# A change to a kernel

A Trainium2 kernel in raw Bass. Each change is traced through the code before it is run; then its result is given, and at the end why.

## The inputs

From the reference program:

~~~python
kernel_name = 'mk_conv_attn_hybrid_d2_conv_nhwc768_r4_8cf580'
~~~

The reference program's inputs, by name, type and shape:

~~~text
x: float32 [4, 16, 16, 192]
L0_conv_in_proj_w: float32 [192, 192]
L0_conv_conv_w: float32 [96, 1, 3, 3]
L0_conv_conv_b: float32 [96]
L0_conv_x_proj_w: float32 [4, 44, 96]
L0_conv_dt_projs_w: float32 [4, 96, 12]
L0_conv_dt_projs_b: float32 [4, 96]
L0_conv_A_logs: float32 [384, 16]
L0_conv_Ds: float32 [384]
L0_conv_out_norm_g: float32 [96]
L0_conv_out_norm_b: float32 [96]
L0_conv_out_proj_w: float32 [192, 96]
L1_attn_w_qkv: float32 [576, 192]
L1_attn_b_qkv: float32 [576]
L1_attn_w_proj: float32 [192, 192]
L1_attn_b_proj: float32 [192]
L1_attn_projection: float32 [64, 16]
L1_ffn_Wq: float32 [192, 192]
L1_ffn_bq: float32 [192]
L1_ffn_Wk: float32 [192, 192]
L1_ffn_bk: float32 [192]
L1_ffn_Wv: float32 [192, 192]
L1_ffn_bv: float32 [192]
L1_ffn_Wr: float32 [192, 12]
L1_ffn_br: float32 [12]
L1_ffn_Wo: float32 [192, 192]
L1_ffn_bo: float32 [192]
L1_ffn_ln_g: float32 [192]
L1_ffn_ln_b: float32 [192]
~~~

## The kernel

This version passes the check below. Parts that the changes do not touch are left out, as marked.

~~~python
from contextlib import ExitStack
import concourse.bass as bass
from concourse import mybir
F32 = mybir.dt.float32
BF16 = mybir.dt.bfloat16
ALU = mybir.AluOpType
ACT = mybir.ActivationFunctionType
AX_X = mybir.AxisListType.X
P = 128
IMAGES, SIDE, CH = 4, 16, 192
L = SIDE * SIDE
HALVES = 2
IMG = IMAGES // HALVES
TOK = IMG * L
TILES = TOK // P
CK = CH // 2
DI, NS, RANK, DIRS = 96, 16, 12, 4
GRP = P // NS
UNITS = DI // GRP
# ... lines 20 to 22 left out
XROWS = RANK + 2 * NS
GN_SIZE = CH // 32
HEADS, HD, FEAT, TOPK = 12, 16, 64, 6
HPC = CK // HD
PAIRS = HEADS // 2
# ... lines 28 to 41 left out
PRE_INP = 2
PRE_HI = (2, 3)
PRE_REST = (4, 5)
PRE_MID = (5, 6)
PRE_LO = (6, 7)
PRE_B = 6
PRE_C = 8
# ... lines 49 to 56 stand in the diff
SLOT_COUNT = SCANS * UNITS
FINAL_RING = 8
ATTN_STEPS = (["yT", "yn", "gT", "o", "tn", "tT", "q0", "q1", "q2", "kv00", "kv01", "kv10", "kv11", "cx", "at", "aT",
               "p", "un", "hT", "lg", "cr"])
FFN_STEPS = ["wqk", "wv", "fq", "fk", "fv"] + [f"h{j}" for j in range(TOPK + 2)] + ["cT", "fo", "rn"]
WEIGHT_STEPS = (["w_out", "w_pbd"] + [f"w_qk{i}{rc}{c}" for i in range(2) for rc in range(2) for c in range(2)]
                + ["w_v", "w_proj", "w_f0", "w_f1", "w_f2"])
# ... lines 64 to 69 stand in the diff
            if 0 <= i - late < len(steps)]
def side_work():
    beside = [[] for _ in range(SLOT_COUNT)]
    for at, step in ((1, "xh"), (3, "conv0"), (4, "conv1"), (6, "silu"), (8, "z")):
# ... lines 74 to 93 stand in the diff
    if step in NO_PRODUCT:
        return []
    if step in WEIGHT_STEPS:
        return [step]
    if step[0] == "h" and step[1:].isdigit():
        j = int(step[1:])
        return [f"pt{n}{j - 1}"] * (0 < j <= TOPK) + [f"pv{n}{j - 2}"] * (j > 1) + [f"s{n}{j}"] * (j < TOPK)
    return [f"{step}_{n}"]
def preparing(u, at):
    n = (u - at) // UNITS + 1
    if u == 0 and at < 0:
        return 1
    return n if (u - at) % UNITS == 0 and 1 <= n < SCANS and (at >= 0 or n > 1) else None
def ring_plan():
    beside, rest = side_work()
    names = ["w_in", "w_xp", "w_dt", "w_fold", "w_alog", "gm", "gv", "xh_0", "z_0", "d0", "B0", "C0"]
    for u in range(SLOT_COUNT):
        if preparing(u, PRE_RAW):
            names.append(f"d{preparing(u, PRE_RAW)}")
        for item in beside[u]:
            names += products(*item)
        for part, at in (("B", PRE_B), ("C", PRE_C)):
            if preparing(u, at):
                names.append(f"{part}{preparing(u, at)}")
    early = len(names)
    for item in rest:
        names += products(*item)
    plan, held = {}, [0] * FINAL_RING
    for i, name in enumerate(names):
        at = i % RING if i < early else (i - early) % FINAL_RING
        plan[name] = (i, at, held[at])
        held[at] += 1
    return plan
def hybrid_kernel(nc, x, in_proj_w, conv_w, conv_b, x_proj_w, dt_w, dt_b, A_logs, Ds, norm_g, norm_b, out_proj_w,
# ... lines 128 to 131 left out
    with ExitStack() as ctx:
        ctx.enter_context(nc.allow_non_contiguous_dma(reason="small parameter vectors"))
        def sb(name, shape, dt=F32):
            return ctx.enter_context(nc.sbuf_tensor(name, shape, dt))
        def shared(name, *tenants):
            def words(shape, dt):
                n = 1
                for d in shape[1:]:
                    n *= d
                return n * (2 if dt == BF16 else 4) // 4
            room = sb(name, [P, max(sum(words(*t) for t in tenant) for tenant in tenants)])
            views = []
            for tenant in tenants:
                at = 0
                for shape, dt in tenant:
                    ap = room[0:shape[0], at:at + words(shape, dt)]
                    at += words(shape, dt)
                    if dt == BF16:
                        ap = ap.bitcast(BF16)
                    dims = "abcde"[:len(shape) - 1]
                    if len(dims) > 1:
                        ap = ap.rearrange(f"p ({' '.join(dims)}) -> p {' '.join(dims)}",
                                          **{d: shape[1 + i] for i, d in enumerate(dims)})
                    views.append(ap)
            return views
        def sem(name):
            return ctx.enter_context(nc.semaphore(name))
        step_bc = [ctx.enter_context(nc.psum_tensor(f"step_bc{i}", [P, TOK], F32)) for i in range(2)]
        inp_bc = [ctx.enter_context(nc.psum_tensor(f"inp_bc{i}", [P, TOK], F32)) for i in range(2)]
        y_acc = ctx.enter_context(nc.psum_tensor("y_acc", [P, TOK], F32))
        banks = [ctx.enter_context(nc.psum_tensor(f"ring{i}", [P, TOK], F32)) for i in range(RING)]
        banks += step_bc + inp_bc + [y_acc]
        def bank(name):
            return banks[ring[name][1]]
        x_tok = sb("x_tok", [P, HALVES * TILES, CH])
        opw = sb("opw", [CK, 2, DI])
        cw = sb("cw", [DI, 9])
        cb = sb("cb", [DI, 2])
        dtb = sb("dtb", [DI, DIRS])
        dsk = sb("dsk", [DI, DIRS])
        gb = sb("gb", [P, 4, CH])
        proj = sb("proj", [FEAT, HD])
        wr = sb("wr", [CK + 1, 2, HEADS])
        wo = sb("wo", [CK, 2, CH])
        ident = sb("ident", [P, P])
        avg6 = sb("avg6", [CK, CK])
        band = sb("band", [P, 2 * DI - GRP])
        spread = sb("spread", [DI, PER_CHUNK, P], BF16)
        dmatch = sb("dmatch", [CK, HD])
        tri = sb("tri", [1, HEADS, HEADS])
        slot_no = sb("slot_no", [CK, TOPK])
        neg_half = sb("neg_half", [P, 8])
        a_log = sb("a_log", [P, DIRS * UNITS])
        a_neg = sb("a_neg", [P, DIRS * UNITS])
        outT = sb("outT", [DI, CH])
        dsum = sb("dsum", [DI, 1])
        qw = sb("qw", [CK + 1, 2, HEADS * FEAT])
        kvw = sb("kvw", [CK + 1, 2, 2, HPC * FEAT + CK])
        pjT = sb("pjT", [CK + 1, 2, CH])
# ... lines 191 to 199 stand in the diff
                                                        ([DIRS * UNITS, P], F32)], [([P, TILES, DI], F32)],
                                             [([P, TILES, CH], F32)])
        sg, gT = shared("room_i", [([DI, TOK], F32)], [([DI, TOK], F32)])
        prob, probT = ([sb(f"{name}{i}", [P, 2, 2, L]) for i in range(IMG)] for name in ("prob", "probT"))
        fq = [sb("fq0", [P, 2, L])]
        fk = [sb(f"fk{i}", [P, 2, L]) for i in range(IMG)]
        fv, cx = ([sb(f"{name}{i}", [P, 2, CK]) for i in range(IMG)] for name in ("fv", "cx"))
        wsv = [sb(f"wsv{i}", [CK + 1, 2, CK]) for i in range(IMG)]
        wos = [sb(f"wos{i}", [CK + 1, CH]) for i in range(IMG)]
        xpad, wsel1 = shared("room_w", [([DI, IMG, SIDE + 2, SIDE + 2], F32)], [([CK + 1, 2, 2, TOPK * 2 * HD], F32)])
        wsel = [sb("wsel0", [CK + 1, 2, 2, TOPK * 2 * HD]), wsel1]
        pbd, cT0 = shared("room_j", [([CK, HPC * FEAT], F32)], [([CK + 1, L], F32)])
        cT = [cT0, sb("cT1", [CK + 1, L])]
        stack = sb("stack", [DI, 2, CHUNKS, 2 * TOK], BF16)
        b_rep = sb("b_rep", [P, 2, TOK])
        c_rep = sb("c_rep", [P, 2, TOK])
        pre_w = sb("pre_w", [DI, DIRS, DI + 2 * P])
        spl = sb("spl", [DI, TOK])
        spe = sb("spe", [DI, TOK])
        sps = sb("sps", [DI, TOK])
        step2 = sb("step2", [DI, 2, TOK])
        hi = sb("hi", [DI, 2, TOK], BF16)
        mid = sb("mid", [DI, 2, TOK], BF16)
        lo = sb("lo", [DI, 2, TOK], BF16)
        sel_m = sb("sel_m", [CK, IMG, 2, TOPK, HD])
        sel_u = sb("sel_u", [CK, IMG, 2, TOPK, HD])
        (xs_room,) = shared("room_g", [([P, HALVES, DIRS, TOK], F32)])
        xs = xs_room[0:DI]
        later = xs_room[:, 0, 1:DIRS, :].rearrange("p k t -> p (k t)")
        fq.append(xs_room[:, 0, 0, :].rearrange("p (c l) -> p c l", c=2))
        n = TILES * CH
        ao = later[:, 0:n].rearrange("p (t c) -> p t c", t=TILES)
        res = later[:, n:2 * n].rearrange("p (t c) -> p t c", t=TILES)
        conv_out = [acc[:, b * (SIDE + 2):b * (SIDE + 2) + SIDE, :].rearrange("p y x -> p (y x)") for b in range(IMG)]
        gst = sb("gst", [CK, 2 * IMAGES, 6])
        gmv = sb("gmv", [CK, 2 * IMAGES, 2])
        gdv = sb("gdv", [CK, 2 * IMAGES])
        gmean = sb("gmean", [CK, 2 * IMAGES])
        gva = sb("gva", [CK, 2 * IMAGES])
        gve = sb("gve", [CK, 2 * IMAGES])
        gsq = sb("gsq", [CK, 2 * IMAGES])
        grs = sb("grs", [CK, 2 * IMAGES])
        gbi = sb("gbi", [CK, 2 * IMAGES])
        z = sb("z", [P, HALVES, TILES, DI])
        decay = sb("decay", [P, SLOTS, IMG, L])
        state = drive = sb("state", [P, STATE_SLOTS, TOK])
        outp = sb("outp", [P, SLOTS, TOK])
        y_sum = sb("y_sum", [DI, TOK])
        mst = sb("mst", [P, 4, TILES, 6])
        mv = sb("mv", [P, 4, TILES, 2])
        rs = sb("rs", [P, 4, TILES])
        tT = sb("tT", [CK + 1, 2, TOK])
        aT = hT = tT
        v1 = sb("v1", [P, TILES, HEADS, HD + 1])
        cbd = sb("cbd", [P, IMG, PAIRS, 2 * (HD + 1)])
        arec = sb("arec", [P, TILES, HEADS])
        rin = sb("rin", [CK + 1, 2, IMG])
        lg = sb("lg", [1, IMG, HEADS])
        rank = sb("rank", [1, IMG, HEADS])
        val = sb("val", [1, IMG, 3, HEADS])
        msum = sb("msum", [1, IMG, HEADS])
        col = sb("col", [CK, 3, 2, IMG])
        hot = sb("hot", [CK, 2, 2, IMG, TOPK])
        nmax = [sb(f"nmax{i}", [P, 2, 2]) for i in range(2)]
        nmaxs = [sb(f"nmaxs{i}", [P, 2, 2]) for i in range(2)]
        psum_row = [sb(f"psum_row{i}", [P, 2, 2]) for i in range(2)]
        prec = [sb(f"prec{i}", [P, 2, 2]) for i in range(2)]
        gn_banks = [step_bc[0], step_bc[1], inp_bc[0], inp_bc[1]]
        S = {n: sem("s_" + n) for n in (
            "w_in w_xp w_alog w_small w_gb w_qkv w_proj w_ffn w_wo w_bo zeroed const const2 ones ident filled repl small neg_a "
# ... lines 270 to 276 stand in the diff
        S["x"] = [sem(f"s_x{h}") for h in range(HALVES)]
        for n in ("key", "prob_max", "prob_bias", "prob", "prob_rec"):
            S[n] = [sem(f"s_{n}{i}") for i in range(2)]
        free = [sem(f"s_free{i}") for i in range(FINAL_RING)]
        beside, rest = side_work()
        def fetched(eng, name):
            eng.wait_ge(S["filled"], ring[name][0] + 1)
        def reuse(eng, name):
            _, at, held = ring[name]
            if held:
                eng.wait_ge(free[at], held)
# ... lines 288 to 295 left out
        def _(sp):
            for h in range(HALVES):
                sp.dma_start(x_tok[:, h * TILES:(h + 1) * TILES, :], x_d[:, h * TILES:(h + 1) * TILES, :]).then_inc(S["x"][h], 16)
            sp.dma_start(inw[:], in_proj_w.rearrange("(o p) c -> p o c", p=DI)).then_inc(S["w_in"], 16)
            sp.dma_start(xpw[:], x_proj_w.rearrange("k r c -> r k c")).then_inc(S["w_xp"], 16)
            sp.dma_start(dtw[:], dt_w.rearrange("k c r -> c k r")).then_inc(S["w_xp"], 16)
            sp.dma_start(alog[:], A_logs.rearrange("(g c) n -> g (c n)", c=GRP)).then_inc(S["w_alog"], 16)
            sp.dma_start(cw[:], conv_w.rearrange("c a y x -> c (a y x)")).then_inc(S["w_small"], 16)
            sp.dma_start(cb[:, 0:1], conv_b.rearrange("(c a) -> c a", a=1)).then_inc(S["w_small"], 16)
            sp.dma_start(dtb[:], dt_b.rearrange("k c -> c k")).then_inc(S["w_small"], 16)
            sp.dma_start(dsk[:], Ds.rearrange("(k c) -> c k", c=DI)).then_inc(S["w_small"], 16)
            sp.dma_start(opw[:], out_proj_w.rearrange("(o p) c -> p o c", p=CK)).then_inc(S["w_in"], 16)
            for i, v in enumerate((norm_g, norm_b)):
                sp.dma_start(gb[:, i, 0:DI], v.rearrange("(a c) -> a c", a=1).to_broadcast([P, DI])).then_inc(S["w_gb"], 16)
            for i, v in enumerate((ln_g, ln_b)):
                sp.dma_start(gb[:, 2 + i, :], v.rearrange("(a c) -> a c", a=1).to_broadcast([P, CH])).then_inc(S["w_gb"], 16)
            sp.dma_start(qkvw[:, :, 0:CH], w_qkv.rearrange("(o p) c -> p o c", p=CK)).then_inc(S["w_qkv"], 16)
            sp.dma_start(qkvw[:, :, CH], b_qkv.rearrange("(o p) -> p o", p=CK)).then_inc(S["w_qkv"], 16)
            sp.dma_start(proj[:], projection).then_inc(S["w_qkv"], 16)
            sp.dma_start(pjw[:, :, 0:CH], w_proj.rearrange("(o p) c -> p o c", p=CK)).then_inc(S["w_proj"], 16)
            sp.dma_start(pjw[:, :, CH], b_proj.rearrange("(o p) -> p o", p=CK)).then_inc(S["w_proj"], 16)
            for i, (w, b) in enumerate(((Wq, bq), (Wk, bk), (Wv, bv))):
                sp.dma_start(fw[:, i, :, :], w.rearrange("(o p) c -> p o c", p=CK)).then_inc(S["w_ffn"], 16)
                sp.dma_start(fT[:, i, :, CH], b.rearrange("(o p) -> p o", p=CK)).then_inc(S["w_ffn"], 16)
            sp.dma_start(wr[0:CK, :, :], Wr.rearrange("(o p) c -> p o c", p=CK)).then_inc(S["w_wo"], 16)
            sp.dma_start(wr[CK:CK + 1, 1, :], br.rearrange("(a c) -> a c", a=1)).then_inc(S["w_wo"], 16)
            sp.dma_start(wo[:], Wo.rearrange("(o p) c -> p o c", p=CK)).then_inc(S["w_wo"], 16)
            for i in range(IMG):
                sp.dma_start(wos[i][CK:CK + 1, :], bo.rearrange("(a c) -> a c", a=1)).then_inc(S["w_bo"], 16)
            for n in range(SCANS):
                if n >= 2:
                    sp.wait_ge(S["bc_inp"], UNITS * (n - 1))
                for part, (src, s) in enumerate(((hi, "hi"), (mid, "mid"), (lo, "lo"))):
                    sp.wait_ge(S[s], 2 * (n + 1))
                    for j in range(CHUNKS):
                        sp.dma_start(stack[CHUNK * part:CHUNK * (part + 1), n % 2, j, :],
                                     src[CHUNK * j:CHUNK * (j + 1), :, :]).then_inc(S["stack"], 16)
            for n in range(IMAGES):
                h, b = n // IMG, n % IMG
                sp.wait_ge(S["fin"], n + 1)
                sp.dma_start(out_d[:, 2 * n:2 * n + 2, :], res[:, 2 * b:2 * b + 2, :]).then_inc(S["outd"][b], 16)
            for b in range(IMG):
                sp.wait_ge(S["outd"][b], 16 * HALVES)
        @block.gpsimd
        def _(pool):
# ... lines 341 to 343 left out
            g.memset(pmask[:], 1.0).then_inc(S["zeroed"], 1)
# ... lines 345 to 347 left out
            g.memset(tri[:], 1.0).then_inc(S["zeroed"], 1)
# ... lines 349 to 369 left out
            def inv_sqrt(dst, src, ready, count, done):
                pool.wait_ge(S[ready], count)
                g.tensor_tensor(dst, src, neg_half[0:dst.shape[0], 0:dst.shape[1]], ALU.pow).then_inc(S[done], 1)
# ... lines 373 to 388 left out
            def orders(h):
                pool.wait_ge(S["xs0"], IMG * (h + 1))
                grid = xs[:, h, 0, :].rearrange("p (b y x) -> p b x y", b=IMG, x=SIDE)
                rows = xs[:, h, 0, :].rearrange("p (b l) -> p b l", b=IMG)
# ... lines 393 to 395 left out
                g.tensor_copy(xs[:, h, 2, :].rearrange("p (b l) -> p b l", b=IMG), rows[:, :, ::-1]).then_inc(S["xs"], 1)
# ... lines 397 to 399 left out
            def series(n):
# ... lines 401 to 403 left out
                g.tensor_scalar(sps[:], spe[:], -0.5, 1.0, ALU.mult, ALU.add).then_inc(S["sp_t"], 1)
                pool.wait_ge(S["sp_t"], n + 1)
                g.tensor_tensor(sps[:], sps[:], spe[:], ALU.mult).then_inc(S["sp_s"], 1)
# ... lines 407 to 409 left out
            def weigh(u):
# ... lines 411 to 416 left out
                g.tensor_tensor(outp[:, u % SLOTS, :], state[:, u % STATE_SLOTS, :], c_rep[:, n % 2, :],
                                ALU.mult).then_inc(S["outp"], 1)
            def side(step, n):
# ... lines 420 to 426 left out
                if step == "yn":
                    pool.wait_ge(S["norm_y"], 3 * (n + 1))
                    g.tensor_tensor(yn[:, ts, :], yn[:, ts, :], z[:, h, ts, :], ALU.mult).then_inc(S["gate"], 1)
                if step == "cr":
                    taken(pool, f"cr_{n}")
                    if n >= IMG:
                        pool.wait_ge(S["sel"], 4 * (n - 1))
                    for i in range(2):
                        for u, w in ((0, 1), (1, 2)):
                            g.tensor_scalar(hot[:, u, i, b, :], slot_no[:], col[:, 0, i, b:b + 1], col[:, w, i, b:b + 1],
                                            ALU.is_equal, ALU.mult).then_inc(S["hot"], 1)
                    pool.wait_ge(S["hot"], 4 * (n + 1))
                    if n >= IMG:
                        fetched(pool, f"wv_{n - IMG}")
                    for i in range(2):
                        g.tensor_tensor(sel_m[:, b, i, :, :], dmatch[:].unsqueeze(1).to_broadcast([CK, TOPK, HD]),
                                        hot[:, 0, i, b, :].unsqueeze(2).to_broadcast([CK, TOPK, HD]), ALU.mult).then_inc(S["sel"], 1)
                        g.tensor_tensor(sel_u[:, b, i, :, :], dmatch[:].unsqueeze(1).to_broadcast([CK, TOPK, HD]),
                                        hot[:, 1, i, b, :].unsqueeze(2).to_broadcast([CK, TOPK, HD]), ALU.mult).then_inc(S["sel"], 1)
                if step == "rn":
                    pool.wait_ge(S["norm_r"], 4 * (n + 1))
                    g.tensor_tensor(res[:, ts, :], res[:, ts, :], x_tok[:, 2 * n:2 * n + 2, :], ALU.add).then_inc(S["fin"], 1)
# ... lines 449 to 468 left out
        def _(act):
# ... lines 470 to 477 left out
            src = bank("w_xp")[0:DI, 0:DIRS * XROWS].rearrange("p (k r) -> p k r", k=DIRS)
# ... lines 479 to 493 left out
            def front(step, h):
# ... lines 495 to 500 left out
                if step == "z":
                    src = bank(f"z_{h}")[:, 0:TILES * DI].rearrange("p (t c) -> p t c", t=TILES)
                    fetched(act, f"z_{h}")
                    a.copy(z[:, h, :, :], src).then_inc(S["z_kept"], 1)
                    if h:
                        act.wait_ge(S["gate_s"], h)
                    a.activation(ze[:], src, ACT.Exp, scale=-1.0).then_inc(freed(f"z_{h}"), 1)
# ... lines 508 to 526 left out
            def weights(step):
                if step == "w_out":
                    evac("w_out", (outT[:], bank("w_out")[0:DI, 0:CH]))
                elif step[:4] == "w_qk":
                    i, rc, c = (int(d) for d in step[4:])
                    rows, n = CK + c, HPC * FEAT
# ... lines 533 to 541 left out
            def pre_raw(n):
# ... lines 543 to 545 left out
                a.activation(step2[:, 0, :], bank(f"d{n}")[0:DI, :], ACT.Identity,
                             bias=dtb[:, n % DIRS:n % DIRS + 1]).then_inc(freed(f"d{n}"), 1)
# ... lines 548 to 554 left out
            def pre_bc(n, which):
                name, dst, gone = (f"B{n}", b_rep, "drive") if which == "B" else (f"C{n}", c_rep, "outp")
                fetched(act, name)
                if n >= 2:
                    act.wait_ge(S[gone], UNITS * (n - 1))
                a.copy(dst[:, n % 2, :], bank(name)[:, :]).then_inc(freed(name), 1)
# ... lines 561 to 565 left out
            def pre_mid(n, i):
                act.wait_ge(S["rest"], 2 * n + i + 1)
# ... lines 568 to 593 left out
            def side(step, n):
# ... lines 595 to 608 left out
                elif step == "hT":
                    fetched(act, name)
                    for c in range(2):
                        a.activation(hT[0:CK, c, img], bank(name)[0:CK, c * L:(c + 1) * L], ACT.Copy,
                                     accum_out=rin[0:CK, c, b:b + 1]).then_inc(S["router_in"] if c == 0 else freed(name), 1)
                elif step[:2] == "kv":
# ... lines 615 to 617 left out
                    a.copy(v1[:, t, j * HPC:(j + 1) * HPC, 0:HD],
                           bank(name)[:, HPC * FEAT:HPC * FEAT + CK].rearrange("p (h d) -> p h d", d=HD)).then_inc(freed(name), 1)
                elif step == "cx":
                    fetched(act, name)
                    src = bank(name)[:, 0:PAIRS * 2 * (HD + 1)].rearrange("p (i d) -> p i d", i=PAIRS)
                    a.copy(cbd[0:FEAT, b, :, 0:HD + 1], src[0:FEAT, :, 0:HD + 1]).then_inc(S["ctx_lo"], 1)
                    a.copy(cbd[FEAT:P, b, :, HD + 1:], src[FEAT:P, :, HD + 1:]).then_inc(freed(name), 1)
                elif step == "wqk":
# ... lines 626 to 628 left out
                    src = bank(name)[:, 0:4 * CK].rearrange("p (i c j d) -> p i c j d", i=2, c=2, j=TOPK)
                    evac(name, *[(wsel[p][0:CK + c, i, c, :].rearrange("p (j d) -> p j d", j=TOPK)[:, :, 0:HD],
                                  src[0:CK + c, i, c, :, :]) for i in range(2) for c in range(2)])
                elif step == "wv":
                    src = bank(name)
# ... lines 634 to 682 left out
        def _(dve):
            v = nc.vector
            v.memset(decay[:], 0.0).then_inc(S["ones"], 1)
            v.memset(tT[CK:CK + 1, :, :], 1.0).then_inc(S["ones"], 1)
# ... lines 687 to 691 left out
            for i in range(4):
                h, c = i // 2, i % 2
                dve.wait_ge(S["gn_turned"], i + 1)
                for b in range(IMG):
                    v.bn_stats(gst[:, c * IMAGES + h * IMG + b, :], gn_banks[i][0:CK, b * L:(b + 1) * L]).then_inc(S["gn_stats"], 1)
# ... lines 697 to 700 left out
            v.tensor_scalar(a_log[:], bank("w_alog")[:, 0:DIRS * UNITS], LOG_MAX, None, ALU.min).then_inc(freed("w_alog"), 1)
            fetched(dve, "gm")
            dve.wait_ge(S["gn_stats"], 16)
            v.tensor_copy(gmean[:], bank("gm")[0:CK, 0:8]).then_inc(freed("gm"), 1)
# ... lines 705 to 707 left out
            v.tensor_tensor(gsq[:], gdv[:], gdv[:], ALU.mult).then_inc(S["gn_dev"], 1)
            dve.wait_ge(S["gn_dev"], 2)
            v.tensor_tensor(gva[:], gsq[:], gmv[:, :, 1], ALU.add).then_inc(S["gn_var"], 1)
            fetched(dve, "gv")
            v.tensor_scalar(gve[:], bank("gv")[0:CK, 0:8], 1e-5, None, ALU.add).then_inc(freed("gv"), 1)
            taken(dve, "gv")
            v.tensor_scalar(gmean[:], gmean[:], -1.0, None, ALU.mult).then_inc(S["gn_eps"], 1)
            dve.wait_ge(S["gn_rsqrt"], 1)
            v.tensor_tensor(gbi[:], gmean[:], grs[:], ALU.mult).then_inc(S["gn_bias"], 1)
            dve.wait_ge(S["w_small"], 64)
            v.reduce_sum(dsum[:], dsk[:], AX_X).then_inc(S["small"], 1)
            def front(step, h):
                if step in ("conv0", "conv1"):
                    for i in (range(5) if step == "conv0" else range(5, 9)):
                        window = xpad[:].rearrange("p b y x -> p (b y) x")[:, i // 3:i // 3 + ACC_ROWS, i % 3:i % 3 + SIDE]
                        sums = acc[:]
                        if i == 0:
# ... lines 725 to 727 left out
                            v.tensor_scalar(sums, window, cw[:, 0:1], cb[:, 0:1], ALU.mult, ALU.add).then_inc(S["conv"], 1)
                        else:
                            dve.wait_ge(S["conv"], 9 * h + i)
                            v.scalar_tensor_tensor(sums, window, cw[:, i:i + 1], sums, ALU.mult, ALU.add).then_inc(S["conv"], 1)
                if step == "silu":
                    dve.wait_ge(S["conv"], 9 * (h + 1))
                    dve.wait_ge(S["conv_e"], 4 * (h + 1))
                    for b in range(IMG):
                        img = slice(b * L, (b + 1) * L)
                        v.tensor_tensor(xs[:, h, 0, img], conv_out[b], sg[:, img], ALU.mult).then_inc(S["xs0"], 1)
                    v.memset(wsel[h][:], 0.0).then_inc(S["wsel_zero"], 1)
                if step == "z":
                    dve.wait_ge(S["z_kept"], h + 1)
                    dve.wait_ge(S["gate_e"], 2 * (h + 1))
                    v.tensor_tensor(z[:, h, :, :], z[:, h, :, :], ze[:], ALU.mult).then_inc(S["gate_s"], 1)
            def weights(step):
                if step == "w_out":
                    dve.wait_ge(S["w_qkv"], 48)
                    dve.wait_ge(S["ident"], 1)
                    v.tensor_copy(prep[:], proj[:].unsqueeze(1).to_broadcast([FEAT, HPC, HD])).then_inc(S["repl"], 1)
                    v.tensor_copy(irep[:], ident[0:FEAT, 0:FEAT].unsqueeze(1).to_broadcast([FEAT, HPC, FEAT])).then_inc(S["repl"], 1)
                if step == "w_pbd":
                    fetched(dve, "w_pbd")
                    dve.wait_ge(S["const"], 8)
                    v.scalar_tensor_tensor(pbd[:], bank("w_pbd")[0:CK, 0:HPC * FEAT], float(HD) ** -0.25,
                                           pmask[:].rearrange("p a b -> p (a b)"), ALU.mult, ALU.mult).then_inc(freed("w_pbd"), 1)
# ... lines 754 to 756 left out
            v.tensor_scalar(a_neg[:], a_neg[:], -1.0, None, ALU.mult).then_inc(S["neg_a"], 1)
# ... lines 758 to 761 left out
            def pre_ln(n):
                dve.wait_ge(S["sp_ln"], n + 1)
                v.scalar_tensor_tensor(spl[:], spe[:], SERIES_BELOW, spl[:], ALU.is_ge, ALU.mult).then_inc(S["sp_l"], 1)
# ... lines 765 to 770 left out
            def pre_inp(n):
# ... lines 772 to 775 left out
                v.tensor_tensor(step2[:, 1, :], step2[:, 0, :], xs[:, h, k, :], ALU.mult).then_inc(S["step"], 1)
            def left_of_hi(n, i):
                dve.wait_ge(S["hi"], 2 * n + i + 1)
                v.tensor_tensor(step2[:, i, :], step2[:, i, :], hi[:, i, :], ALU.subtract).then_inc(S["rest"], 1)
            def drive_of(u):
# ... lines 781 to 786 left out
                v.tensor_tensor(drive[:, u % STATE_SLOTS, :], b_rep[:, n % 2, :], inp_bc[u % 2][:, :],
                                ALU.mult).then_inc(S["drive"], 1)
            def scan(u):
                dve.wait_ge(S["drive"], u + 1)
                dve.wait_ge(S["decay"], u + 1)
                v.tensor_tensor_scan(state[:, u % STATE_SLOTS, :], decay[:, u % SLOTS, :, :].rearrange("p b l -> p (b l)"),
                                     drive[:, u % STATE_SLOTS, :], 0.0, ALU.mult, ALU.add).then_inc(S["state"], 1)
            def add_y(n):
                h, k = n // DIRS, n % DIRS
                dve.wait_ge(S["y_mm"], UNITS * (n + 1))
                rows = y_sum[:].rearrange("p (b l) -> p b l", b=IMG)
# ... lines 798 to 800 left out
                if k == 0:
# ... lines 802 to 804 left out
                    v.scalar_tensor_tensor(y_sum[:], xs[:, h, 0, :], dsum[:, 0:1], y_acc[0:DI, :],
                                           ALU.mult, ALU.add).then_inc(S["y_ev"], 1)
                elif k == 2:
                    v.tensor_tensor(rows, rows, y_acc[0:DI, :].rearrange("p (b l) -> p b l", b=IMG)[:, :, ::-1],
                                    ALU.add).then_inc(S["y_ev"], 1)
                else:
                    for b in range(IMG):
                        src = y_acc[0:DI, b * L:(b + 1) * L].rearrange("p (x y) -> p x y", x=SIDE)
                        if k == 3:
                            src = src[:, ::-1, ::-1]
                        v.tensor_tensor(turned[:, b, :, :], turned[:, b, :, :], src, ALU.add).then_inc(S["y_ev" if b else "y_part"], 1)
            def statistics(n, i, src_of, tag, eps):
# ... lines 817 to 823 left out
                v.tensor_scalar(mv[:, i, 2 * b:2 * b + 2, 1], mv[:, i, 2 * b:2 * b + 2, 1], eps, None, ALU.add).then_inc(S["eps_" + tag], 1)
            def normed(n, i, dst, src_of, tag):
                b = n % IMG
                dve.wait_ge(S["rsqrt_" + tag], n + 1)
                for t in range(2):
                    v.tensor_scalar(dst[:, 2 * b + t, :], src_of(t), mv[:, i, 2 * b + t, 0:1], rs[:, i, 2 * b + t:2 * b + t + 1],
                                    ALU.subtract, ALU.mult).then_inc(S["norm_" + tag], 1)
            def normed_affine(n, i, dst, src_of, tag, gain, bias, product=None):
                b = n % IMG
                dve.wait_ge(S["rsqrt_" + tag], n + 1)
                dve.wait_ge(S["w_gb"], 64)
                each = 3 if product else 4
                for t in range(2):
                    v.scalar_tensor_tensor(dst[:, 2 * b + t, :], src_of(t), mv[:, i, 2 * b + t, 0:1], gain, ALU.subtract,
                                           ALU.mult).then_inc(freed(product) if product and t == 1 else S["norm_" + tag], 1)
                dve.wait_ge(S["norm_" + tag], each * n + each - 2)
                if product:
                    taken(dve, product)
                for t in range(2):
                    v.scalar_tensor_tensor(dst[:, 2 * b + t, :], dst[:, 2 * b + t, :], rs[:, i, 2 * b + t:2 * b + t + 1], bias,
                                           ALU.mult, ALU.add).then_inc(S["norm_" + tag], 1)
            def residual(dst, src, name):
                fetched(dve, name)
                v.tensor_tensor(dst, src, bank(name)[:, 0:2 * CH].rearrange("p (t c) -> p t c", t=2), ALU.add).then_inc(freed(name), 1)
                taken(dve, name)
            def route(n):
                b = n % IMG
                name = f"lg_{n}"
                fetched(dve, name)
                lg_, val_, rank_, msum_ = lg[:, b, :], val[:, b, :, :], rank[:, b, :], msum[:, b, :]
                v.tensor_scalar(lg_, bank(name)[0:1, 0:HEADS], 1.0 / L, None, ALU.mult).then_inc(freed(name), 1)
                taken(dve, name)
                li = lg_.unsqueeze(2).to_broadcast([1, HEADS, HEADS])
                lj = lg_.unsqueeze(1).to_broadcast([1, HEADS, HEADS])
                v.tensor_tensor(eq[:], lj, li, ALU.is_equal).then_inc(S["logit_eq"], 1)
                v.tensor_tensor(gt[:], lj, li, ALU.is_gt).then_inc(S["rank"], 1)
                dve.wait_ge(S["logit_eq"], n + 1)
                v.tensor_tensor(eqt[:], eq[:], tri[:], ALU.mult).then_inc(S["rank"], 1)
                dve.wait_ge(S["rank"], 5 * n + 2)
                v.tensor_tensor(eq[:], gt[:], eqt[:], ALU.add).then_inc(S["rank"], 1)
                dve.wait_ge(S["rank"], 5 * n + 3)
                v.reduce_sum(rank_, eq[:], AX_X).then_inc(S["rank"], 1)
                dve.wait_ge(S["rank"], 5 * n + 4)
                v.tensor_scalar(val_[:, 2, :], rank_, float(TOPK), None, ALU.is_lt).then_inc(S["rank"], 1)
                dve.wait_ge(S["rank"], 5 * n + 5)
                v.tensor_tensor(gt[:], tri[:], val_[:, 2, :].unsqueeze(1).to_broadcast([1, HEADS, HEADS]), ALU.mult).then_inc(S["slot_of"], 1)
                v.tensor_tensor(msum_, val_[:, 2, :], lg_, ALU.add).then_inc(S["slot_of"], 1)
# ... lines 871 to 878 stand in the diff
                fetched(dve, name)
                v.tensor_reduce(nmax[p][:, m % 2, :], bank(name)[:, :].rearrange("p (q k) -> p q k", q=2), AX_X, ALU.max).then_inc(S["prob_max"][p], 1)
                dve.wait_ge(S["prob_max"][p], m + 1)
                if m >= 2:
                    dve.wait_ge(S["prob"][p], m - 1)
                v.tensor_scalar(nmaxs[p][:, m % 2, :], nmax[p][:, m % 2, :], -(HD ** -0.5), None, ALU.mult).then_inc(S["prob_bias"][p], 1)
            def sum_reciprocal(n, j):
# ... lines 886 to 888 left out
            def weighted(n, j):
# ... lines 890 to 893 left out
                v.tensor_tensor(cx[p][:, :, j * HD:(j + 1) * HD], bank(name)[:, 0:2 * HD].rearrange("p (q d) -> p q d", q=2),
                                prec[p][:, m % 2, :].unsqueeze(2).to_broadcast([P, 2, HD]), ALU.mult).then_inc(freed(name), 1)
            def side(step, n):
                h, b = n // IMG, n % IMG
                p = b
                name = f"{step}_{n}"
                ts = slice(2 * b, 2 * b + 2)
                tk = x_tok[:, 2 * n:2 * n + 2, :]
                if step in WEIGHT_STEPS:
                    weights(step)
                elif step in ("conv0", "conv1", "z", "silu"):
                    front(step, n)
                elif step == "yT":
                    fetched(dve, name)
                    statistics(n, 0, lambda t: bank(name)[:, t * DI:(t + 1) * DI], "y", 1e-5)
                elif step == "yn":
                    src = f"yT_{n}"
                    normed_affine(n, 0, yn, lambda t: bank(src)[:, t * DI:(t + 1) * DI], "y", gb[:, 0, 0:DI], gb[:, 1, 0:DI], src)
                elif step == "o":
                    residual(tk, tk, name)
                    statistics(n, 1, lambda t: tk[:, t, :], "t", 1e-5)
                elif step == "tn":
                    normed(n, 1, tn, lambda t: tk[:, t, :], "t")
                elif step[0] == "q":
                    fetched(dve, name)
                    i = 2 * int(step[1])
                    v.tensor_scalar(qp[:, i:i + 2, b * L:(b + 1) * L], bank(name)[:, :].rearrange("p (i l) -> p i l", i=2),
                                    KERNEL_EPS, KERNEL_EPS, ALU.add, ALU.max).then_inc(freed(name), 1)
                elif step[:2] == "kv":
                    t, j, w = 2 * b + int(step[2]), int(step[3]), HPC * FEAT
                    fetched(dve, name)
                    v.tensor_scalar(kp[:, t, j * w:(j + 1) * w], bank(name)[:, 0:w], KERNEL_EPS, KERNEL_EPS,
                                    ALU.add, ALU.max).then_inc(S["key"][b], 1)
                elif step == "at":
                    fetched(dve, name)
                    src = bank(name)[:, 0:2 * HEADS * (HD + 1)].rearrange("p (t h d) -> p t h d", t=2, h=HEADS)
                    v.reciprocal(arec[:, ts, :].unsqueeze(3), src[:, :, :, HD:HD + 1]).then_inc(S["a_rec"], 1)
                    dve.wait_ge(S["a_rec"], n + 1)
                    for t in range(2):
                        v.tensor_tensor(ao[:, 2 * b + t, :].rearrange("p (h d) -> p h d", d=HD), src[:, t, :, 0:HD],
                                        arec[:, 2 * b + t, :].unsqueeze(2).to_broadcast([P, HEADS, HD]),
                                        ALU.mult).then_inc(S["att"] if t == 0 else freed(name), 1)
# ... lines 936 to 938 left out
                elif step == "un":
                    normed(n, 2, hn, lambda t: tk[:, t, :], "u")
                elif step == "lg":
                    route(n)
                elif step == "cr":
                    fetched(dve, name)
                    if n >= IMG:
                        dve.wait_ge(S["hot"], 4 * (n - 1))
                    v.tensor_copy(col[:, :, :, b], bank(name)[0:CK, 0:6].rearrange("p (u i) -> p u i", u=3)).then_inc(freed(name), 1)
# ... lines 948 to 952 left out
                        weighted(n, j - 2)
                    if j < TOPK:
                        row_max(n, j)
                elif step == "fo":
                    if h:
                        dve.wait_ge(S["outd"][b], 16 * h)
                    residual(res[:, ts, :], hn[:, ts, :], name)
                    statistics(n, 3, lambda t: res[:, 2 * b + t, :], "r", 1e-12)
                elif step == "rn":
                    normed_affine(n, 3, res, lambda t: res[:, 2 * b + t, :], "r", gb[:, 2, :], gb[:, 3, :])
            pre_clip(0)
            pre_ln(0)
            pre_max(0)
            pre_inp(0)
            left_of_hi(0, 0)
            left_of_hi(0, 1)
            front("z", 0)
            for u in range(SLOT_COUNT):
                if u % UNITS == ADD_Y and u > UNITS:
                    add_y(u // UNITS - 1)
# ... lines 973 to 981 left out
                for item in beside[u - LAG] if u >= LAG else []:
                    side(*item)
            scan(SLOT_COUNT - 1)
            add_y(SCANS - 1)
            for item in beside[SLOT_COUNT - LAG]:
                side(*item)
            for item in rest:
                side(*item)
        @block.tensor
        def _(pe):
            t_ = nc.tensor
            idn = ident[:]
            def begin(name):
                reuse(pe, name)
                return bank(name)
            def done(ins):
# ... lines 998 to 1102 left out
            def sum_states(u):
# ... lines 1104 to 1108 left out
                t_.matmul(y_acc[0:DI, :], band[:, at:at + DI], outp[:, u % SLOTS, :],
                          start=(g12 == 0), stop=(g12 == UNITS - 1)).then_inc(S["y_mm"], 1)
# ... lines 1111 to 1140 left out
            def side(step, n):
# ... lines 1142 to 1162 left out
                if step == "yT":
                    pe.wait_ge(S["y_ev"], DIRS * (h + 1))
# ... lines 1165 to 1193 left out
                elif step == "cx":
                    for tj in ("00", "01", "10", "11"):
                        taken(pe, f"kv{tj}_{n}")
                    w = 2 * (HD + 1)
                    for i in range(PAIRS):
# ... lines 1199 to 1202 left out
                    done(ins)
                elif step == "at":
                    taken(pe, f"cx_{n}")
                    w = 2 * (HD + 1)
                    for t in range(2):
                        for i in range(PAIRS):
                            at = (t * PAIRS + i) * w
                            ins = t_.matmul(b_[:, at:at + w], qp[:, i, at0 + t * P:at0 + (t + 1) * P], cbd[:, b, i, :],
                                            start=True, stop=True)
                    done(ins)
# ... lines 1213 to 1216 left out
                elif step == "p":
                    taken(pe, f"aT_{n}")
                    for t in range(2):
                        for c in range(2):
                            ins = t_.matmul(b_[:, t * CH:(t + 1) * CH], aT[0:CK + c, c, at0 + t * P:at0 + (t + 1) * P],
                                            pjT[0:CK + c, c, :], start=(c == 0), stop=(c == 1))
                    done(ins)
                elif step == "hT":
                    pe.wait_ge(S["norm_u"], 2 * (n + 1))
                    turn(b_, hn, b)
                elif step == "lg":
                    taken(pe, f"hT_{n}")
                    pe.wait_ge(S["w_wo"], 48)
                    for c in range(2):
# ... lines 1231 to 1240 stand in the diff
                    pe.wait_ge(S["sel"], 4 * (n + 1))
                    for i in range(2):
                        for c in range(2):
                            for o in range(2):
                                ins = t_.matmul(b_[0:CK + c, (2 * i + c) * CK:(2 * i + c + 1) * CK],
                                                fT[:, i, o, c * CK:(c + 1) * CK + c],
                                                sel_m[:, b, o, :, :].rearrange("p a b -> p (a b)"), start=(o == 0), stop=(o == 1))
                    done(ins)
                elif step == "wv":
# ... lines 1250 to 1253 left out
                    for o in range(2):
                        ins = t_.matmul(b_[0:CK, CH:2 * CH], sel_u[:, b, o, :, :].rearrange("p a b -> p (a b)"), wo[:, o, :],
                                        start=(o == 0), stop=(o == 1))
                    done(ins)
                elif step in ("fq", "fk"):
                    wi = int(step == "fk")
# ... lines 1260 to 1264 left out
                    done(ins)
                elif step == "fv":
# ... lines 1267 to 1271 left out
                    done(ins)
                    for w in "qkv":
                        taken(pe, f"f{w}_{n}")
# ... lines 1275 to 1314 left out
def kernel(**inputs):
# ... lines 1316 to 1321 left out
    for name in _INS:
        a = _np.ascontiguousarray(inputs[name])
        arrays[f"in_{name}_dram"] = a
        args.append(nc.dram_tensor(f"in_{name}_dram", a.shape, _mybir.dt.from_np(a.dtype), kind="ExternalInput").ap())
    for i, (shape, dtype) in enumerate(_OUTS):
        dt = _mybir.dt.from_np(_np.dtype(dtype))
        args.append(nc.dram_tensor(f"out_{i}_dram", shape, dt, kind="ExternalOutput").ap())
    hybrid_kernel(nc, *args)
    r = _run(nc, [arrays], core_ids=[0])
    got = tuple(r.results[0][f"out_{i}_dram"] for i in range(len(_OUTS)))
    return got[0]
~~~

## The check

Each version is built for the chip and then run in the instruction-level simulator with its race detector on. The run must end, and the outputs must be finite and agree with the reference within bounds. A version can fail by a data race, a semaphore race, a deadlock, NaN or inf, wrong values, a read of memory that it has not written, or a refusal by the build. The simulator fills memory that was never written with NaN and refuses most reads of bytes that still belong to an earlier tile.

## Change 1, to the kernel above

~~~diff
--- before.py
+++ after.py
@@ -49,8 +49,9 @@
 LOG_MAX = 82.0
 CONST2 = 3 + 1 + HPC + TOPK
 ONES = 7
-STAGGER = (1,3)
-BESIDE_SECOND = 56
+MIX = 2
+STAGGER = 3
+FIRST_STEP = 4
 ADD_Y = 3
 ACC_ROWS = IMG * (SIDE + 2) - 2
 SCANS = HALVES * DIRS
@@ -64,6 +65,9 @@
 PE_COST = {"q0": 2.4, "q1": 2.4, "q2": 2.4, "kv00": 2.3, "kv01": 2.3, "kv10": 2.3, "kv11": 2.3, "cx": 3, "at": 3.5, "wqk": 2,
            "wv": 2, "fq": 2.4, "fk": 2.4, "fv": 2, "o": 3, "p": 3, "lg": 4, "h0": 3, "h1": 3.5, "h2": 3.5, "h3": 3.5, "h4": 3.5, "h5": 3.5}
 PE_COST_ELSE = 1.5
+PE_ROOM = 4.0
+UNITS_AFTER = {step: 1 for step in ("q0", "q1", "q2", "kv00", "kv01", "kv10", "wqk", "wv", "fq", "fk")} | {"cr": 3}
+UNITS_AFTER_ELSE = 2
 NO_PRODUCT = {"yn", "tn", "un", "rn", "conv0", "conv1", "silu"}
 def staggered(steps, pair, behind):
     return [(steps[i - late], n) for i in range(len(steps) + behind) for n, late in zip(pair, (0, behind))
@@ -74,20 +78,29 @@
         beside[at].append((step, 1))
     for i, step in enumerate(WEIGHT_STEPS):
         beside[12 + 2 * i].append((step, 0))
-    order = staggered(ATTN_STEPS + FFN_STEPS, (0, 1), STAGGER[0])
-    first = DIRS * UNITS + 5
-    with_costs = [PE_COST.get(step, PE_COST_ELSE) for step, _ in order[:BESIDE_SECOND]]
-    done = 0.0
-    for u in range(first, SLOT_COUNT):
-        while order and done < sum(with_costs) * (u + 1 - first) / (SLOT_COUNT - first) - 1e-6:
-            done += PE_COST.get(order[0][0], PE_COST_ELSE)
-            beside[u].append(order.pop(0))
-    second = staggered(ATTN_STEPS + FFN_STEPS, (2, 3), STAGGER[1])
-    attn, second = second[:2 * len(order)], second[2 * len(order):]
+    steps = ATTN_STEPS + FFN_STEPS
+    done, ready = [0, 0], [DIRS * UNITS + FIRST_STEP, DIRS * UNITS + FIRST_STEP + 1]
+    order = []
+    for u in range(DIRS * UNITS, SLOT_COUNT):
+        held = 0.0
+        for n in (0, 1):
+            if ready[n] > u or done[n] >= (len(steps) if n == 0 else done[0]):
+                continue
+            step = steps[done[n]]
+            if held and held + PE_COST.get(step, PE_COST_ELSE) > PE_ROOM:
+                continue
+            held += PE_COST.get(step, PE_COST_ELSE)
+            beside[u].append((step, n))
+            done[n] += 1
+            ready[n] = u + UNITS_AFTER.get(step, UNITS_AFTER_ELSE)
+    for i in range(min(done), len(steps)):
+        order += [(steps[i], n) for n in (0, 1) if i >= done[n]]
+    second = staggered(ATTN_STEPS + FFN_STEPS, (2, 3), STAGGER)
+    attn, second = second[:MIX * len(order)], second[MIX * len(order):]
     rest = []
     while attn:
-        rest += attn[:2] + order[:1]
-        attn, order = attn[2:], order[1:]
+        rest += attn[:MIX] + order[:1]
+        attn, order = attn[MIX:], order[1:]
     rest += order + second
     return beside, rest
 def products(step, n):
@@ -191,9 +204,10 @@
         fT = sb("fT", [CK, 3, 2, CH + 1])
         qkvw, pjw, fw, kp = shared("room_a", [([CK, 6, CH + 1], F32), ([CK, 2, CH + 1], F32), ([CK, 3, 2, CH], F32)],
                                    [([P, TILES, HEADS * FEAT], F32)])
-        xnT, irep, prep, pmask, qp, gt, eq, eqt, valr = shared(
+        xnT, irep, prep, pmask, qp = shared(
             "room_b", [([CK, 2, HALVES * TOK], F32), ([FEAT, HPC, FEAT], F32), ([FEAT, HPC, HD], F32), ([CK, HPC, FEAT], F32)],
-            [([P, PAIRS, TOK], F32)], [([1, HEADS, HEADS], F32)] * 3 + [([1, IMG, 3 * HEADS, HD], F32)])
+            [([P, PAIRS, TOK], F32)])
+        gt, eq, eqt = (sb(name, [1, HEADS, HEADS]) for name in ("gt", "eq", "eqt"))
         acc, hn = shared("room_e", [([DI, ACC_ROWS, SIDE], F32)], [([P, TILES, CH], F32)])
         inT, dtT, yn = shared("room_f", [([CK, 2, CH], F32), ([RANK, DIRS, DI], F32)], [([P, TILES, DI], F32)])
         inw, xpw, dtw, alog, ze, tn = shared("room_h", [([DI, 2, CH], F32), ([XROWS, DIRS, DI], F32), ([DI, DIRS, RANK], F32),
@@ -270,7 +284,7 @@
             "gn_turned gn_stats gn_dev gn_var gn_eps gn_rsqrt gn_bias xn padded z_kept gate_e gate_s conv conv_e xs0 xs "
             "a_exp sp_t sp_s sp_l sp_max sp_in sp_exp sp_ln step hi rest mid lo stack bc_step bc_inp decay drive state outp y_mm y_ev y_part "
             "stat_y agg_y eps_y rsqrt_y norm_y gate stat_t agg_t eps_t rsqrt_t norm_t ctx_lo a_rec att "
-            "stat_u agg_u eps_u rsqrt_u norm_u router_in logit_eq rank slot_of vals val_rows hot sel "
+            "stat_u agg_u eps_u rsqrt_u norm_u router_in logit_eq rank slot_of vals hot sel "
             "stat_r agg_r eps_r rsqrt_r norm_r wsel_zero fin"
         ).split()}
         S["outd"] = [sem(f"s_outd{b}") for b in range(IMG)]
@@ -871,8 +885,6 @@
                 dve.wait_ge(S["slot_of"], 2 * (n + 1))
                 v.reduce_sum(val_[:, 0, :], gt[:], AX_X).then_inc(S["vals"], 1)
                 v.tensor_tensor(val_[:, 1, :], msum_, lg_, ALU.subtract).then_inc(S["vals"], 1)
-                dve.wait_ge(S["vals"], 2 * (n + 1))
-                v.tensor_copy(valr[:, b, :, :], val_.rearrange("p a b -> p (a b)").unsqueeze(2).to_broadcast([1, 3 * HEADS, HD])).then_inc(S["val_rows"], 1)
             def row_max(n, j):
                 p, m = n % IMG, n // IMG * TOPK + j
                 name = f"s{n}{j}"
@@ -1231,10 +1243,10 @@
                         ins = t_.matmul(b_[0:1, 0:HEADS], rin[0:CK + c, c, b:b + 1], wr[0:CK + c, c, :], start=(c == 0), stop=(c == 1))
                     done(ins)
                 elif step == "cr":
-                    pe.wait_ge(S["val_rows"], n + 1)
+                    pe.wait_ge(S["vals"], 2 * (n + 1))
                     for u in range(3):
                         for i in range(2):
-                            rows = valr[:, b, u * HEADS + i * HPC:u * HEADS + (i + 1) * HPC, :].rearrange("p a b -> p (a b)")
+                            rows = val[:, b, u, i * HPC:(i + 1) * HPC].unsqueeze(2).to_broadcast([1, HPC, HD])
                             ins = t_.matmul(b_[0:CK, 2 * u + i:2 * u + i + 1], rows, ident[0:1, 0:1], start=True, stop=True)
                     done(ins)
                 elif step == "wqk":
~~~

### Trace

1. The diff, in order.
 - Constants: `STAGGER` becomes 3; `BESIDE_SECOND` goes; `MIX = 2` and `FIRST_STEP = 4` come.
 - `PE_ROOM`, `UNITS_AFTER` and `UNITS_AFTER_ELSE` set the pacing.
 - `side_work` places the steps of images 0 and 1 greedily in units 48 to 95; the leftovers are mixed with the steps of images 2 and 3.
 - `gt, eq, eqt` leave `room_b` for their own [1, 12, 12] buffers; `valr` goes.
 - Semaphore `val_rows` goes, with the DVE wait on `vals` and the `tensor_copy` to `valr`.
 - PE `cr` waits for `vals >= 2 * (n + 1)` and reads `val` through a step-0 broadcast.

2. Space. `room_b` held max(2048+384+96+384 = 2912, 3072, 432+1152 = 1584) = 3072 words, and still holds 3072. The new buffers add 3*144*4 = 1728 bytes per partition. The growth is small and the total cannot be formed, because some of the size constants are left out.

3. Does `vals` cover all three rows of `val`? Rows 0 and 1 carry the two `vals` increments. Row 2 increments `rank`, and DVE waits for `rank >= 5 * n + 5` before it issues the two `slot_of` instructions and then the `vals` ones. So 2(n+1) implies all three rows. The removed `vals` wait only served the removed copy. Rewriting `val[:, 0]` in `route(2)` comes after DVE's `cr` of image 0, whose `fetched(dve, name)` proves that the PE read finished. This closes.

4. Is the new stationary operand legal? It is one SBUF partition with free dims [6, step 1] and [16, step 0], 96 columns in all, into `b_[0:96, one column]`. The partition comes from dim 0, and later dims are element steps, which is what the Trainium skill's SBUF page requires. The columns keep the old order: each head value 16 times. The Trainium skill does not say that a zero step is refused in a matmul. Nothing printed makes this a fault.

5. The new buffers `gt, eq, eqt` are written by `route` before they are read. `eqt` is written by `tensor_tensor(eqt[:], eq[:], tri[:])` under the `logit_eq` wait. They no longer overlay `qp`. This closes.

6. Now the schedule. GRP = 8, UNITS = 12, SLOT_COUNT = 96; the step list has 21 + 16 = 37 entries. `ready = [52, 53]`.
 - Image 0: yT 52, yn 54, gT 56, o 58, tn 60, tT 62, q0 64, q1 65, q2 66, kv00 67, kv01 68, kv10 69, kv11 70.
 - Image 1: yT 53, yn 55, gT 57, o 59, tn 61, tT 63. From 65 to 70 `q0` costs 2.4 beside 2.3 or 2.4, above 4.0, so it is skipped. It goes in at 71.

7. Middle and last trips.
 - Image 0: cx 72, at 74, aT 76, p 78, un 80, hT 82, lg 84, cr 86, wqk 89, wv 90, fq 91, fk 92, fv 93, h0 95.
 - Image 1: q1 73, q2 75, kv00 76 (1.5+2.3 = 3.8 fits), kv01 77, kv10 79, kv11 80, cx 83, at 85, aT 87, p 94 (cost 3 does not fit beside wqk, wv, fq, fk or fv).
 - At the end `done = [27, 17]`.
 `order` therefore has 10 entries for image 1 alone, un, hT, lg, cr, wqk, wv, fq, fk, fv, h0 (indices 0 to 9), then 20 alternating entries: h1_0 at 10, up to fo_0 at 26 and rn_1 at 29. Length 30.

8. The mix takes two entries of `attn` and then one of `order`. With a stagger of 3, step i of image 2 (i >= 3) has index 2i-3 in `second`, and step i of image 3 (i <= 33) has index 2i+4. `attn` is `second[:60]`. `lg_1` comes in round 2 and `lg_2` (index 35) in round 17, so the shared counters `rank` and `vals` still see images in rising order. No counter fault there.

9. Do the buffers held per `b` survive? `aT = hT = tT`: one buffer, sliced per image half. ACT `hT` of image 1 writes `hT[0:CK, c, img]`; it comes in round 1. `tT_3` is step 5, index 14, so round 7, and uses the same b = 1 half. In `order`, fq_1 is round 6, fk_1 round 7 and fv_1 round 8, each after that round's two `attn` entries. So the emission runs fq_1, tT_3, kv00_2, fk_1, q0_3, kv01_2, fv_1.

10. Is ACT's evacuation of `tT_3` into `tT` ordered against PE's fk_1 read? fk_1 is two products after tT_3. Its `reuse` waits for the product 8 places back, not tT_3. kv00_2 needs image 2's tT only. The lines of `fk` (1260 to 1264) and ACT's `tT` lines are left out, but fq, fk and fv are the feature products of the hidden image: `wsel` and `wsv` supply the weights, and `hT` is the only printed transposed hidden buffer. The ACT write and the PE read then have nothing printed between them. In the old order fv_1 stood in the units beside the scan, before tT_3 on PE; the skill's TensorE page says matmuls complete in program order, so tT_3's `filled` already proved those reads finished. That protection is gone.

11. Could a hidden ACT wait on fv_1 save it? q0_3 needs tT_3 evacuated, and PE issues q0_3 before fv_1. Such a wait would make a cycle, so it cannot give a pass.

12. Other buffers. `hn`: un_2 (index 31, round 15) writes `hn[:, 0:2]`, yet `residual(res[:, ts, :], hn[:, ts, :], name)` for fo_0 runs in round 26. Both run on DVE, in that order, so image 0's residual takes image 2's data. The old leftovers numbered 18, fo_0 was at 69-56 = 13, so round 13, before round 15. wv_2 (index 41, round 20) likewise renews the image-half-0 weights ahead of fo_0.

13. Weighing. The `vals` handshake and the broadcast operand hold. The new order breaks buffer lifetimes: the `hn` clobber is certain on DVE and gives wrong values late. Before it, in round 7, ACT writes the `tT` half that PE's fk_1 reads, unordered as far as the printed lines show, and the race detector should meet that first. The forecast is a data race, with wrong values as the next candidate and a cycle only if a hidden guard exists.

Verdict before the run: it fails with a data race (chance of passing: 4 in 100).

### Result

The version was refused by the build.

~~~text
AssertionError: matmul: the stationary operand (lhsT) lowers to [[72, 1], [1, 6], [0, 16]], which must be a [K, M] pattern with exactly one free dimension (got 3 dims including the partition dim); slice or rearrange lhsT so its free dims merge (the compiler back end: "RHS AP can only have one free dimension")
  line 1341, in kernel: hybrid_kernel(nc, *args)
  line 1002, in hybrid_kernel: @block.tensor
  line 1313, in _: side(*item)
  line 1250, in side: ins = t_.matmul(b_[0:CK, 2 * u + i:2 * u + i + 1], rows, ident[0:1, 0:1], start=True, stop=True)
~~~

## Trying a fix

The message refuses `rows` in PE's `cr`: [[72, 1], [1, 6], [0, 16]] is one partition, six values of `val` at step 1, and a repeat of 16 at step 0. Outside `perf_mode=DoubleRow`, a stationary operand may have one free dimension, and these cannot merge. The change's `unsqueeze(2).to_broadcast([1, HPC, HD])` set it off; step 4 let it pass. The repeat must come from elsewhere without the copy: six accumulating products, one per j, pair a contiguous 96-column row of zeros and sixteen ones with six `val` entries at step 6. Restoring `valr` in `room_b` would overlay `qp`. Steps 9 and 12 also hold: 30 leftovers at `MIX = 2` put un_2 (round 15) before fo_0 (round 26), and tT_3 before fk_1. `MIX = 1` is needed.

~~~diff
--- before.py
+++ after.py
@@ -50,5 +50,5 @@
 CONST2 = 3 + 1 + HPC + TOPK
 ONES = 7
-MIX = 2
+MIX = 1
 STAGGER = 3
 FIRST_STEP = 4
@@ -209,4 +209,5 @@
             [([P, PAIRS, TOK], F32)])
         gt, eq, eqt = (sb(name, [1, HEADS, HEADS]) for name in ("gt", "eq", "eqt"))
+        head_row = sb("head_row", [1, 2 * CK - HD])
         acc, hn = shared("room_e", [([DI, ACC_ROWS, SIDE], F32)], [([P, TILES, CH], F32)])
         inT, dtT, yn = shared("room_f", [([CK, 2, CH], F32), ([RANK, DIRS, DI], F32)], [([P, TILES, DI], F32)])
@@ -285,5 +286,5 @@
             "a_exp sp_t sp_s sp_l sp_max sp_in sp_exp sp_ln step hi rest mid lo stack bc_step bc_inp decay drive state outp y_mm y_ev y_part "
             "stat_y agg_y eps_y rsqrt_y norm_y gate stat_t agg_t eps_t rsqrt_t norm_t ctx_lo a_rec att "
-            "stat_u agg_u eps_u rsqrt_u norm_u router_in logit_eq rank slot_of vals hot sel "
+            "stat_u agg_u eps_u rsqrt_u norm_u router_in logit_eq rank slot_of vals hot sel head_row "
             "stat_r agg_r eps_r rsqrt_r norm_r wsel_zero fin"
         ).split()}
@@ -699,4 +700,7 @@
             v.memset(decay[:], 0.0).then_inc(S["ones"], 1)
             v.memset(tT[CK:CK + 1, :, :], 1.0).then_inc(S["ones"], 1)
+            v.memset(head_row[:, 0:CK - HD], 0.0).then_inc(S["head_row"], 1)
+            v.memset(head_row[:, CK - HD:CK], 1.0).then_inc(S["head_row"], 1)
+            v.memset(head_row[:, CK:2 * CK - HD], 0.0).then_inc(S["head_row"], 1)
             for i in range(IMG):
                 v.memset(cT[i][CK:CK + 1, :], 1.0).then_inc(S["ones"], 1)
@@ -1244,9 +1248,11 @@
                     done(ins)
                 elif step == "cr":
+                    pe.wait_ge(S["head_row"], 3)
                     pe.wait_ge(S["vals"], 2 * (n + 1))
-                    for u in range(3):
-                        for i in range(2):
-                            rows = val[:, b, u, i * HPC:(i + 1) * HPC].unsqueeze(2).to_broadcast([1, HPC, HD])
-                            ins = t_.matmul(b_[0:CK, 2 * u + i:2 * u + i + 1], rows, ident[0:1, 0:1], start=True, stop=True)
+                    heads = val[:, b, :, :].rearrange("p u h -> p (u h)").rearrange("p (c h) -> p c h", h=HPC)
+                    for j in range(HPC):
+                        at = CK - HD - j * HD
+                        ins = t_.matmul(b_[0:CK, 0:6], head_row[:, at:at + CK], heads[:, :, j],
+                                        start=(j == 0), stop=(j == HPC - 1))
                     done(ins)
                 elif step == "wqk":
~~~

Each stationary slice now has one free dimension, and column 2u + i still receives head i * 6 + c // 16. The three memsets touch disjoint columns and PE waits for all three. With `MIX = 1` only `second[:30]`, ending at p_2, runs among the leftovers; fv_1 (round 8) precedes tT_3 (round 14), and fo_0 precedes un_2. The row adds 704 bytes per partition. Left-out waits, the unseen space total and the new pacing beside the scan remain the risks. Chance of passing: 72 in 100.

The patched version passed the check.

The patched version passed, so six accumulating products with a plain stationary row build and give right values; it was not run on a chip. The patch cures the fault and keeps `valr` gone. `MIX = 1` gives up part of the mixing. No run tested it alone, and "`MIX = 1` is needed" is too strong: another order could also place fo_0 before un_2. The `tT` order rests on left-out `fk` lines and on ACT's left-out `tT` lines.

## Why change 1 failed

Two free dims like these, of counts 6 and 16, merge only if the outer step equals the inner step times the inner count. Here 0*16 = 0, not 1, so both stay. The limit of one free dimension comes from the message. Before the change DVE's `tensor_copy` wrote the repetition into `valr`. Its slices, after `rearrange("p a b -> p (a b)")`, have steps 16 and 1, and 16 = 1*16 merges them into 96 contiguous columns.

On a chip. The build refuses this version, so no program exists and nothing reaches a chip.

The trace in hindsight. Step 4 went wrong. It found the right operand and shape, then closed with "Nothing printed makes this a fault". It leaned on the SBUF page's account of later dims, which is about partitions and steps, and it did not try to merge the two dims.

The printed code held the clue. The `valr` copy had no purpose but to repeat each value 16 times, and the printed stationary operands with several free dims, `sel_u` and `valr`, are flattened with `p a b -> p (a b)`, as is the moving operand `sel_m`.

Step 13 ranked a race first, although a build refusal precedes any run.

Steps 7, 9 and 12 hold on the emission order. The `hn` fault in step 12 follows from DVE's program order, since `un_2` rewrites what `fo_0` still has to read; the `tT` fault is only likely. No run met either. In the patched version the leftovers are placed one per entry of `second`, all by index 29, so `fv_1` (round 8) precedes `tT_3` (round 14), and `fo_0` precedes `un_2` and `wv_2`.

To carry over. When a change feeds a broadcast or sliced view straight to a matmul (outside `perf_mode=DoubleRow`) as the stationary operand, write out its steps and counts and check that the free dims merge into one; a step-0 dim inside a step-1 dim does not. A copy removed in such a change may have existed only to make that row flat.
